# A change to a kernel

A Trainium2 kernel in Tile for eight cores. Each change is traced through the code before it is run; then its result is given, and at the end why.

## The reference

~~~python
import numpy as np
import jax
import jax.numpy as jnp
def _softmax(x, axis=-1):
    return jax.nn.softmax(x, axis=axis)
def _gelu(x):
    return jax.nn.gelu(x, approximate=True)
def _silu(x):
    return jax.nn.silu(x)
def _sigmoid(x):
    return jax.nn.sigmoid(x)
def _layernorm(x, axis=-1, eps=1e-05):
    m = jnp.mean(x, axis=axis, keepdims=True)
    v = jnp.var(x, axis=axis, keepdims=True)
    return (x - m) / jnp.sqrt(v + eps)
def _scatter_add(tgt, idx, src, axis=0):
    return tgt.at[idx].add(src)
def _segment_sum(src, seg, n):
    return jax.ops.segment_sum(src, seg, n)
kernel_name = 'mk_hybrid_d1_jaxref_r8_02353d'
def setup_float32(seed: int=0):
    np.random.seed(seed)
    _w = jnp.asarray
    def _L0_attn_a_setup():
        import jax, jax.numpy as jnp
        import numpy as np
        B, L, D_MODEL, D_STATE = (8, 512, 128, 64)
        key = jax.random.key(0)
        k1, k2, k3, k4 = jax.random.split(key, 4)
        u = jax.random.normal(k1, (B, L, D_MODEL), dtype=jnp.float32)
        A_log = jnp.log(jnp.arange(1, D_STATE + 1, dtype=jnp.float32))
        D = jax.random.normal(k2, (D_MODEL,), dtype=jnp.float32)
        C_re = jax.random.normal(k3, (D_MODEL, D_STATE), dtype=jnp.float32)
        C_im = jax.random.normal(k4, (D_MODEL, D_STATE), dtype=jnp.float32)
        log_dt = jnp.log(jnp.full((D_MODEL,), 0.01, dtype=jnp.float32))
        return {'u': u, 'A_log': A_log, 'D': D, 'C_re': C_re, 'C_im': C_im, 'log_dt': log_dt}
    _L0_attn_a_in = _L0_attn_a_setup()
    def _L0_attn_b_setup():
        import math
        import jax, jax.numpy as jnp
        import numpy as np
        N_EMBD = 128
        N_HEAD = 16
        N_QUERY_SETS = 4
        B, T = (8, 128)
        key = jax.random.key(0)
        kx, kw1, kw2 = jax.random.split(key, 3)
        C = N_EMBD
        x = jax.random.normal(kx, (B, T, C), dtype=jnp.float32)
        W_attn = jax.random.normal(kw1, ((N_QUERY_SETS + 2) * C, C), dtype=jnp.float32) * (1.0 / math.sqrt(C))
        W_proj = jax.random.normal(kw2, (C, N_QUERY_SETS * C), dtype=jnp.float32) * (1.0 / math.sqrt(N_QUERY_SETS * C))
        return {'x': x, 'W_attn': W_attn, 'W_proj': W_proj}
    _L0_attn_b_in = _L0_attn_b_setup()
    def _L0_ffn_setup():
        import jax, jax.numpy as jnp
        import numpy as np
        D_MODEL = 128
        NUM_EXPERTS = 8
        TOP_K = 2
        B, S = (4, 256)
        key = jax.random.key(0)
        ks = jax.random.split(key, 7)
        scale_in = 1.0 / np.sqrt(D_MODEL)
        scale_hid = 1.0 / np.sqrt(2 * D_MODEL)
        return {'x': jax.random.normal(ks[0], (B, S, D_MODEL), dtype=jnp.float32), 'Wg': jax.random.normal(ks[1], (D_MODEL, NUM_EXPERTS), dtype=jnp.float32) * scale_in, 'bg': jnp.zeros((NUM_EXPERTS,), dtype=jnp.float32), 'W1': jax.random.normal(ks[2], (NUM_EXPERTS, D_MODEL, 2 * D_MODEL), dtype=jnp.float32) * scale_in, 'b1': jnp.zeros((NUM_EXPERTS, 2 * D_MODEL), dtype=jnp.float32), 'W2': jax.random.normal(ks[3], (NUM_EXPERTS, 2 * D_MODEL, D_MODEL), dtype=jnp.float32) * scale_hid, 'b2': jnp.zeros((NUM_EXPERTS, D_MODEL), dtype=jnp.float32)}
    _L0_ffn_in = _L0_ffn_setup()
    _d = {'L0_attn_a_u': _L0_attn_a_in['u'], 'L0_attn_a_A_log': _L0_attn_a_in['A_log'], 'L0_attn_a_D': _L0_attn_a_in['D'], 'L0_attn_a_C_re': _L0_attn_a_in['C_re'], 'L0_attn_a_C_im': _L0_attn_a_in['C_im'], 'L0_attn_a_log_dt': _L0_attn_a_in['log_dt'], 'L0_attn_b_W_attn': _L0_attn_b_in['W_attn'], 'L0_attn_b_W_proj': _L0_attn_b_in['W_proj'], 'L0_ffn_Wg': _L0_ffn_in['Wg'], 'L0_ffn_bg': _L0_ffn_in['bg'], 'L0_ffn_W1': _L0_ffn_in['W1'], 'L0_ffn_b1': _L0_ffn_in['b1'], 'L0_ffn_W2': _L0_ffn_in['W2'], 'L0_ffn_b2': _L0_ffn_in['b2']}
    _x0 = _d['L0_attn_a_u']
    _d['L0_attn_a_u'] = jax.random.normal(jax.random.fold_in(jax.random.key(0), 1), (16, 256, 128), dtype=_x0.dtype)
    del _x0
    return _d
def reference_float32(L0_attn_a_u, L0_attn_a_A_log, L0_attn_a_D, L0_attn_a_C_re, L0_attn_a_C_im, L0_attn_a_log_dt, L0_attn_b_W_attn, L0_attn_b_W_proj, L0_ffn_Wg, L0_ffn_bg, L0_ffn_W1, L0_ffn_b1, L0_ffn_W2, L0_ffn_b2):
    def _L0_attn_a_ref(u, A_log, D, C_re, C_im, log_dt):
        import jax, jax.numpy as jnp
        import numpy as np
        B, L, D_MODEL, D_STATE = (8, 512, 128, 64)
        L_ = u.shape[1]
        dt = jnp.exp(log_dt)
        A = -jnp.exp(A_log)
        t = jnp.arange(L_, dtype=u.dtype)
        at = dt[:, None, None] * A[None, None, :] * t[None, :, None]
        K = jnp.einsum('mn,mln->ml', C_re, jnp.exp(at))
        u_f = jnp.fft.rfft(u.transpose(0, 2, 1), n=2 * L_)
        k_f = jnp.fft.rfft(K, n=2 * L_)
        y = jnp.fft.irfft(u_f * k_f, n=2 * L_)[..., :L_]
        return y.transpose(0, 2, 1) + u * D
    def _L0_attn_b_ref(x, W_attn, W_proj):
        import math
        import jax, jax.numpy as jnp
        import numpy as np
        N_EMBD = 128
        N_HEAD = 16
        N_QUERY_SETS = 4
        B, T = (8, 128)
        Bz, Tz, C = x.shape
        hd = C // N_HEAD
        scale = 1.0 / math.sqrt(hd)
        qkv = x @ W_attn.T
        parts = jnp.split(qkv, N_QUERY_SETS + 2, axis=-1)
        k = parts[-2].reshape(Bz, Tz, N_HEAD, hd).transpose(0, 2, 1, 3)
        v = parts[-1].reshape(Bz, Tz, N_HEAD, hd).transpose(0, 2, 1, 3)
        causal = jnp.tril(jnp.ones((Tz, Tz), dtype=bool))
        outs = []
        for g in range(N_QUERY_SETS):
            q = parts[g].reshape(Bz, Tz, N_HEAD, hd).transpose(0, 2, 1, 3)
            att = jnp.einsum('bhqd,bhkd->bhqk', q, k) * scale
            att = jnp.where(causal, att, -jnp.inf)
            att = jax.nn.softmax(att, axis=-1)
            y = jnp.einsum('bhqk,bhkd->bhqd', att, v)
            outs.append(y.transpose(0, 2, 1, 3).reshape(Bz, Tz, C))
        combined = jnp.concatenate(outs, axis=-1)
        return combined @ W_proj.T
    def _L0_ffn_ref(x, Wg, bg, W1, b1, W2, b2):
        import jax, jax.numpy as jnp
        import numpy as np
        D_MODEL = 128
        NUM_EXPERTS = 8
        TOP_K = 2
        B, S = (4, 256)
        Bb, Ss, D = x.shape
        E = Wg.shape[1]
        xf = x.reshape(-1, D)
        logits = xf @ Wg + bg
        probs = jax.nn.softmax(logits, axis=-1)
        w, idx = jax.lax.top_k(probs, TOP_K)
        w = w / jnp.sum(w, axis=-1, keepdims=True)
        comb = jnp.sum(jax.nn.one_hot(idx, E, dtype=xf.dtype) * w[..., None], axis=1)
        h = jax.nn.relu(jnp.einsum('nd,edh->enh', xf, W1) + b1[:, None, :])
        y = jnp.einsum('enh,ehd->end', h, W2) + b2[:, None, :]
        out = jnp.einsum('end,ne->nd', y, comb)
        return out.reshape(Bb, Ss, D)
    x = L0_attn_a_u
    x = x + _L0_attn_a_ref(_layernorm(x, axis=-1), L0_attn_a_A_log, L0_attn_a_D, L0_attn_a_C_re, L0_attn_a_C_im, L0_attn_a_log_dt)
    x = x + _L0_ffn_ref(_layernorm(x, axis=-1), L0_ffn_Wg, L0_ffn_bg, L0_ffn_W1, L0_ffn_b1, L0_ffn_W2, L0_ffn_b2)
    x = x + _L0_attn_b_ref(_layernorm(x, axis=-1), L0_attn_b_W_attn, L0_attn_b_W_proj)
    x = x + _L0_ffn_ref(_layernorm(x, axis=-1), L0_ffn_Wg, L0_ffn_bg, L0_ffn_W1, L0_ffn_b1, L0_ffn_W2, L0_ffn_b2)
    return x
_drawn_inputs = setup_float32
def setup_float32(seed=0):
    import zlib
    import numpy as np
    out = dict(_drawn_inputs(seed))
    spreads = {'L0_attn_a_log_dt': (-4.605170249938965, 0.2),
     'L0_ffn_bg': (0.0, 0.8),
     'L0_ffn_b1': (0.0, 0.8),
     'L0_ffn_b2': (0.0, 0.8)}
    factors = {}
    for name, (base, spread) in spreads.items():
        noise = np.random.default_rng([zlib.crc32(name.encode()), seed]).standard_normal(out[name].shape)
        drawn = base * np.exp(spread * noise) if base else spread * noise
        out[name] = jnp.asarray(drawn.astype(out[name].dtype))
    for name, factor in factors.items():
        out[name] = (out[name] * factor).astype(out[name].dtype)
    return out
def setup_inputs():
    return {k: jnp.asarray(v).astype(jnp.bfloat16) for k, v in setup_float32(0).items()}
def reference(**inputs):
    out = reference_float32(**{k: v.astype(jnp.float32) for k, v in inputs.items()})
    return jax.tree.map(lambda v: v.astype(jnp.bfloat16), out)
~~~

## The kernel

This version passes the check below. Parts that the changes do not touch are left out, as marked.

~~~python
import math
import ml_dtypes
import numpy as np
import concourse.bass as bass
import concourse.tile as tile
from concourse import mybir
BF = mybir.dt.bfloat16
F32 = mybir.dt.float32
U32 = mybir.dt.uint32
I32 = mybir.dt.int32
PEAK = 38.0
ACT = mybir.ActivationFunctionType
ALU = mybir.AluOpType
AX = mybir.AxisListType
PE = mybir.EngineType.PE
ENG = mybir.EngineType
bf16 = ml_dtypes.bfloat16
def input_shard_spec():
    return {"L0_attn_a_u": (("core_a", "core_b", "hbm"), None, None)}
def _tables():
    k = np.arange(256)[:, None].astype(np.float64)
    l = np.arange(256)[None, :].astype(np.float64)
# ... lines 23 to 29 left out
    fk = np.tile(fk[None], (4, 1, 1)).reshape(128, 8 * 512)
# ... lines 31 to 43 left out
    py = (p[:, None] == p[None, :] - 16) * (1 - low)[None, :]
# ... lines 45 to 47 left out
def kernel(tc: tile.TileContext, ins: dict, outs: list) -> None:
# ... lines 49 to 56 left out
    with tc.sbuf_pool(name="const", bufs=1) as cp, tc.sbuf_pool(name="work", bufs=1) as wp:
        alog = cp.tile([128, 1], BF, name="alog")
        for h, q in enumerate((nc.scalar, nc.gpsimd)):
            q.dma_start(alog[64 * h:64 * h + 64, :], ins["L0_attn_a_A_log"][:].unsqueeze(1))
        ldt = cp.tile([128, 128], BF, name="ldt")
        nc.sync.dma_start(ldt[:], ins["L0_attn_a_log_dt"][:].partition_broadcast(128))
        nc.scalar.preload_act_table_set("natural_log_exp_and_others")
        xx = cp.tile([128, 2, 2, 128], BF, name="xx")
        nc.sync.dma_start(xx[:].rearrange("p b c m -> p b (c m)"), x_in.rearrange("b (p c) m -> p b (c m)", c=2))
        x = [xx[:, b] for b in range(2)]
        cdup = cp.tile([128, 2, 64], BF, name="cdup")
        nc.scalar.dma_start(cdup[:], ins["L0_attn_a_C_re"][:, :].unsqueeze(1).to_broadcast([128, 2, 64]))
        bfc = cp.tile([128, 640], BF, name="bfc")
# ... lines 70 to 75 left out
        cs = cp.tile([128, 2, 2, 256], BF, name="cs")
        nc.scalar.dma_start(cs[:], cs_d[:, :].rearrange("p (l c k) -> p l c k", l=2, c=2))
        fk = cp.tile([128, 4, 8, 128], BF, name="fk")
        fkv = fk_d[:, :].rearrange("p (c b k) -> p c b k", b=8, c=4)
        nc.sync.dma_start(fk[:, 2:4], fkv[:, 2:4])
        f32c = cp.tile([128, 38], F32, name="f32c")
# ... lines 82 to 87 left out
        dbc = cp.tile([128, 128], BF, name="dbc")
        nc.sync.dma_start(dbc[:], ins["L0_attn_a_D"][:].partition_broadcast(128))
        wa = cp.tile([128, 6, 128], BF, name="wa")
        nc.sync.dma_start(wa[:], ins["L0_attn_b_W_attn"].rearrange("(s o) c -> o s c", o=128))
        wpr = cp.tile([128, 4, 128], BF, name="wpr")
        nc.sync.dma_start(wpr[:], ins["L0_attn_b_W_proj"].rearrange("c (s k) -> c s k", s=4))
        wgr = cp.tile([128, 8], BF, name="wgr")
        nc.sync.dma_start(wgr[:], ins["L0_ffn_Wg"][:, :])
        wgb = cp.tile([128, 8], BF, name="wgb")
        nc.sync.dma_start(wgb[:], ins["L0_ffn_Wg"][127, :].partition_broadcast(128))
        wg = cp.tile([128, 2, 8], BF, name="wg")
        nc.gpsimd.memset(wg[:, 1, :], 0.0)
        nc.sync.dma_start(wg[127:128, 0, :], ins["L0_ffn_bg"][:].unsqueeze(0))
        w1r = cp.tile([128, 8, 256], BF, name="w1r")
        nc.sync.dma_start(w1r[0:127], ins["L0_ffn_W1"][:, 0:127, :].rearrange("e d h -> d e h"))
        w1l = cp.tile([128, 8, 256], BF, name="w1l")
        nc.sync.dma_start(w1l[:], ins["L0_ffn_W1"][:, 127, :].partition_broadcast(128))
        w1 = cp.tile([128, 8, 256], BF, name="w1")
        nc.sync.dma_start(w1[127:128], ins["L0_ffn_b1"][:, :].unsqueeze(0))
        w2 = cp.tile([128, 16, 128], BF, name="w2")
        nc.sync.dma_start(w2[:], ins["L0_ffn_W2"].rearrange("e (c p) d -> p (e c) d", p=128))
        b2 = cp.tile([8, 128], BF, name="b2")
        nc.sync.dma_start(b2[:], ins["L0_ffn_b2"][:, :])
        jv = wp.tile([128, 40], F32, name="jv")
        nc.gpsimd.iota(jv[:, 0:32], [[-8, 32]], base=0, channel_multiplier=0, allow_small_or_imprecise_dtypes=True)
        nc.gpsimd.iota(jv[:, 32:40], [[-1, 8]], base=0, channel_multiplier=0, allow_small_or_imprecise_dtypes=True)
        eps = wp.tile([128, 1], F32, name="eps")
        nc.vector.memset(eps[:], 1e-5)
        warm = wp.tile([128, 512], BF, name="warm")
        nc.vector.memset(warm[:], 0.0)
        unit = wp.tile([128, 512], BF, name="unit")
        nc.gpsimd.memset(unit[:], 1.0)
        kd = wp.tile([128, 8, 4, 32], BF, name="kd")
        nc.vector.memset(kd[:, :, :, 16:32], 0.0)
        vmt = [wp.tile([128, 2, 544], BF, name="vm%d" % b) for b in range(2)]
        vzt = [wp.tile([128, 2, 544], BF, name="vz%d" % b) for b in range(2)]
        vm = [t_[:, :, 0:512].rearrange("p t (j x) -> p t j x", j=4) for t_ in vmt]
        vz = [t_[:, :, 0:512].rearrange("p t (j x) -> p t j x", j=4) for t_ in vzt]
        xnc = {n: wp.tile([128, 2, 128], BF, name=n + "xn") for n in ("m1a", "m1b", "m2a", "m2b")}
        def ln_bn(src, pfx):
            st = wp.tile([128, 2, 6], F32, name=pfx + "st")
            for t in range(2):
                nc.vector.bn_stats(st[:, t, :], src[:, t, :])
            return st
        def ln_aggr(st, pfx):
            mv = wp.tile([128, 2, 2], F32, name=pfx + "mv")
            for t in range(2):
                nc.vector.bn_aggr(mv[:, t, :], st[:, t, :])
            return mv
        def ln_stats(src, pfx):
            return ln_aggr(ln_bn(src, pfx), pfx)
        def ln_rstd(mv, pfx):
            rs = wp.tile([128, 2], F32, name=pfx + "rs")
            nc.scalar.activation(rs[:], mv[:, :, 1], ACT.Ln, bias=eps[:])
            nc.scalar.activation(rs[:], rs[:], ACT.Exp, scale=-0.5)
            return rs
        half = wp.tile([128, 2, 2], F32, name="half")
        nc.vector.memset(half[:, 0], 0.5)
        nc.vector.memset(half[:, 1], -0.5)
        sd, ri = {}, {}
        def center(src, xn, mv):
            for t in range(2):
                r = nc.vector.tensor_scalar(xn[:, t, 0:127], src[:, t, 0:127], mv[:, t, 0:1], None, ALU.subtract)
            return r
        def spread(mv, xn, pfx, bg):
            sd[pfx] = wp.tile([128, 2], F32, name=pfx + "sd")
            ri[pfx] = wp.tile([128, 2], F32, name=pfx + "ri")
            lv = wp.tile([128, 2], F32, name=pfx + "lv")
            col = xn[:, :, 127:128].rearrange("p t o -> p (t o)")
            if bg:
                nc.vector.tensor_scalar(lv[:], mv[:, :, 1], 1e-5, None, ALU.add)
                nc.gpsimd.tensor_tensor(sd[pfx][:], lv[:], half[:, 0], ALU.pow)
                nc.gpsimd.tensor_copy(col, sd[pfx][:])
                nc.gpsimd.tensor_tensor(ri[pfx][:], lv[:], half[:, 1], ALU.pow)
            else:
                nc.scalar.activation(lv[:], mv[:, :, 1], ACT.Ln, bias=eps[:])
                nc.scalar.activation(col, lv[:], ACT.Exp, scale=0.5)
                nc.scalar.activation(sd[pfx][:], lv[:], ACT.Exp, scale=0.5)
                nc.scalar.activation(ri[pfx][:], lv[:], ACT.Exp, scale=-0.5)
        def pool_rstd(mv, pfx):
            rs = wp.tile([128, 2], F32, name=pfx + "rs")
            nc.vector.tensor_scalar(rs[:], mv[:, :, 1], 1e-5, None, ALU.add)
            nc.gpsimd.tensor_tensor(rs[:], rs[:], half[:, 1], ALU.pow)
            return rs
        def ln_apply(eng, src, dst, mv, rs, m=128):
            for t in range(2):
                r = eng.tensor_scalar(dst[:, t, 0:m], src[:, t, 0:m], mv[:, t, 0:1], rs[:, t:t + 1],
                                  ALU.subtract, ALU.mult)
            return r
        def layernorm(src, dst, pfx, m=128):
            mv = ln_stats(src, pfx)
            ln_apply(nc.vector, src, dst, mv, ln_rstd(mv, pfx), m)
        k1 = wp.tile([128, 4, 128], BF, name="k1")
        x1 = [wp.tile([128, 2, 128], F32, name="x1_%d" % b) for b in range(2)]
        xta1 = wp.tile([128, 256], BF, name="m1axt")
        wpz = wp.tile([128, 2, 4, 128], BF, name="wpz")
        wat = wp.tile([128, 6, 128], BF, name="wat")
        wpt = wp.tile([128, 4, 128], BF, name="wpt")
        with tc.psum_pool(name="ps_k", bufs=1) as pk, tc.manual_schedule(engines={PE, ENG.DVE, ENG.Activation, ENG.Pool}):
            kf = pk.tile([128, 4, 128], F32, name="kf")
            def heat(n):
                for i in range(4 * n):
                    nc.tensor.matmul(kf[:, i % 4], lhsT=warm[:, 0:128], rhs=warm[:, 0:128], start=True, stop=True)
            heat(8)
            nega = wp.tile([128, 1], F32, name="nega")
            dtg = wp.tile([128, 16, 4], F32, name="dtg")
# ... lines 194 to 198 left out
            ar1 = wp.tile([128, 64, 32], F32, name="ar1")
            ar2 = wp.tile([128, 64, 8], F32, name="ar2")
            dtf = dtg[:].rearrange("p g m -> p (g m)").unsqueeze(2)
            e1 = wp.tile([128, 16, 128], BF, name="e1")
            e2 = wp.tile([128, 64, 8], BF, name="e2")
            e2c = wp.tile([128, 16, 4, 8], BF, name="e2c")
            u = wp.tile([128, 2, 2, 128], BF, name="u")
            def ar1_part(eng, q):
                s = slice(16 * q, 16 * q + 16)
                eng.tensor_tensor(ar1[:, s, :], dtf[:, s].to_broadcast([128, 16, 32]),
                                  jv[:, 0:32].unsqueeze(1).to_broadcast([128, 16, 32]), ALU.mult)
            def e1_part(q):
                nc.scalar.activation(e1[:].rearrange("p g x -> p (g x)")[:, 512 * q:512 * q + 512],
                                     ar1[:, 16 * q:16 * q + 16, :].rearrange("p s a -> p (s a)"), ACT.Exp, scale=nega[:])
# ... lines 213 to 223 left out
            ct0 = pk.tile([128, 128], BF, name="tpw")
            nc.tensor.transpose(ct0[:], cdup[:].rearrange("p h n -> p (h n)"), ident)
            heat(8)
            cts = wp.tile([128, 16, 4], BF, name="cts")
# ... lines 228 to 238 left out
            ub = wp.tile([128, 2, 4, 128], BF, name="ub")
            def fwd(b):
                up = pk.tile([128, 4, 128], F32, name="up%d" % b)
                for c in range(4):
                    for lc in range(2):
                        nc.tensor.matmul(up[:, c], lhsT=cs[:, lc, c // 2, (c % 2)::2],
                                         rhs=u[:, b, lc, :], start=(lc == 0), stop=(lc == 1))
                nc.scalar.copy(ub[:, b], up[:])
            for h in range(2):
                ps = slice(64 * h, 64 * h + 64)
                kp = pk.tile([128, 16, 4, 8], F32, name="kp", bufs=2)
# ... lines 250 to 261 left out
            wgd = wp.tile([128, 8], F32, name="wgd")
            pa = [wp.tile([128, 4, 128], BF, name="pa%d" % b) for b in range(2)]
            pb = [wp.tile([128, 4, 128], BF, name="pb%d" % b) for b in range(2)]
            yy = [wp.tile([128, 4, 128], BF, name="yy%d" % b) for b in range(2)]
            dbw = wp.tile([128, 128], F32, name="dbw")
            nc.vector.tensor_scalar(dbw[:], dbc[:], 1.0 / 256, None, ALU.mult)
            kfc = [pk.tile([128, 128], F32, name="kp", bufs=2) for _ in range(2)]
# ... lines 269 to 281 left out
            wps = pk.tile([128, 4, 128], F32, name="up0")
            wpv = wps[:].rearrange("p a b -> p (a b)").bitcast(BF)
            wps2 = pk.tile([128, 4, 128], BF, name="tpw")
# ... lines 285 to 291 left out
            yps = []
            def conv(b, yp):
                for lc in range(2):
                    nc.tensor.matmul(yp[:, lc], lhsT=ident, rhs=x[b][:, lc, :], start=True, stop=False)
                    for c in range(4):
                        nc.tensor.matmul(yp[:, lc], lhsT=cs[:, c % 2, c // 2, lc::2], rhs=yy[b][:, c],
                                         start=False, stop=(c == 3))
                return yp
            for b in range(2):
# ... lines 301 to 314 left out
                        nc.tensor.transpose(wps2[:, t, :], xnc["m1a"][:, t, :], ident)
# ... lines 316 to 320 left out
                if b == 0:
                    yps.append(conv(b, pk.tile([128, 2, 128], F32, name="yp0")))
# ... lines 323 to 329 left out
            for b in range(2):
# ... lines 331 to 334 left out
                for z in range(2):
                    for lo in (16, 256):
                        nc.gpsimd.memset(vzt[b][64 * z:64 * z + 64, z, lo:lo + 272].rearrange("p (j y) -> p j y", j=2)
                                         [:, :, 0:128].rearrange("p j (c e) -> p j c e", c=4)[:, :, :, 0:8], 1.0)
        every = [wp.tile([128, 8, 256], BF, name="every%d" % b) for b in range(2)]
        mine = [wp.tile([128, 2, 128], BF, name="mine%d" % b) for b in range(2)]
        x2 = [wp.tile([128, 2, 128], F32, name="x2_%d" % b) for b in range(2)]
        x3 = [wp.tile([128, 2, 128], F32, name="x3_%d" % b) for b in range(2)]
        scale = 1.0 / math.sqrt(8.0)
        with tc.psum_pool(name="ps", bufs=1, reuse_waits="tile") as pp, tc.manual_schedule(engines={PE}):
            def bank(name, shape=(128, 512), dt=F32, tag="a"):
                return pp.tile(list(shape), dt, tag=tag, name=name, bufs=2 if tag == "a" else 1)
            def big(name, shape):
                return pp.tile(list(shape), F32, tag="st", name=name, bufs=2)
            def heat2(n):
                hb = big("heat", (128, 2, 512))
                for i in range(n):
                    nc.tensor.matmul(hb[:, i % 2], lhsT=warm[:, 0:128], rhs=warm[:], start=True, stop=True)
            def after(inst, prev):
                tc.add_manual_dep(inst.ins, prev.ins.name, mybir.DependencyInfo(
                    mybir.DependencyClass.NoSync, mybir.DependencyReason.DATA), reason="order")
            applied = {}
            tail = []
            def ln_transpose(src, pfx, bg, xn=None, mv=None, split=False, hot=0):
                mv = mv or ln_stats(src, pfx)
                if xn is not None:
                    applied[pfx] = center(src, xn, mv)
                    spread(mv, xn, pfx, bg)
                else:
                    xn = wp.tile([128, 2, 128], BF, name=pfx + "xn")
                    rs = pool_rstd(mv, pfx) if bg or pfx == "at0" else ln_rstd(mv, pfx)
                    if split:
                        yield
                    applied[pfx] = ln_apply(nc.vector, src, xn, mv, rs)
                if hot:
                    heat2(hot)
                for i in range(2 if pfx == "m2a" else 3 * bg):
                    if pfx == "m2a":
                        hb = bank("hz")
                        nc.tensor.matmul(hb[:], lhsT=warm[:, 0:128], rhs=warm[:], start=True, stop=True)
                    yield
                xt = wp.tile([128, 256], BF, name=pfx + "xt")
                tp = bank(pfx + "tp", (128, 2, 128), BF)
                for t in range(2):
                    nc.tensor.transpose(tp[:, t, :], xn[:, t, :], ident)
                if pfx == "m2b":
                    heat2(2)
                dst = xt[:].rearrange("p (m t) -> p t m", t=2)
                if bg or pfx == "at0":
                    applied[pfx + "xt"] = nc.vector.tensor_copy(dst, tp[:])
                else:
                    nc.scalar.copy(dst, tp[:])
                yield
                return xt
            def moe(xs, xo, pfx, bg, alt=False):
# ... lines 390 to 400 left out
                def hidden(g, half=None):
                    if half is None:
                        hp = big(pfx + "hp", (128, 2, 2, 256))
                        h = wp.tile([128, 2, 2, 256], BF, name="h", bufs=4)
                        for i in range(2):
                            for c in range(2):
                                nc.tensor.matmul(hp[:, i, c], lhsT=w1[:, 2 * g + i, c * 128:c * 128 + 128], rhs=xt[:],
                                                 start=True, stop=True)
                        if (pfx, g) == ("m1a", 0):
                            nc.scalar.activation(h[:, 0], hp[:, 0], ACT.Relu)
                            nc.vector.tensor_scalar(h[:, 1], hp[:, 1], 0.0, None, ALU.max)
                        elif alt:
                            for i in range(2):
                                nc.scalar.activation(h[:, i], hp[:, i], ACT.Relu)
                        else:
                            nc.scalar.activation(h[:], hp[:], ACT.Relu)
                        hs[g] = h
                        return
                    if not half:
                        hs[g] = wp.tile([128, 2, 2, 256], BF, name="h", bufs=4)
                    hp = bank(pfx + "hp", (128, 2, 256))
                    for c in range(2):
                        nc.tensor.matmul(hp[:, c], lhsT=w1[:, 2 * g + half, c * 128:c * 128 + 128], rhs=xt[:],
                                         start=True, stop=True)
                    if (bg and not tail) or (half and not bg):
                        nc.vector.tensor_scalar(hs[g][:, half], hp[:], 0.0, None, ALU.max)
                    else:
                        nc.scalar.activation(hs[g][:, half], hp[:], ACT.Relu)
                def scale_act(g):
                    tm = wp.tile([128, 4, 128], BF, name="tm", bufs=6)
                    y = ys.pop(g)
                    for i in range(2):
                        for t in range(2):
                            nc.scalar.activation(tm[:, 2 * i + t], y[:, i, t], ACT.Copy, scale=comb[:, 2 * g + i, t:t + 1])
                    ts[g] = tm
                def outp(g):
                    tag = "v%d" % (g - 2) if alt and g > 1 else "v1" if not alt and not bg and g == 3 else "a"
                    y = bank(pfx + "y", (128, 2, 2, 128), tag=tag)
                    h = hs.pop(g)
                    for i in range(2):
                        for t in range(2):
                            for c in range(2):
                                nc.tensor.matmul(y[:, i, t, :], lhsT=h[:, i, c, t::2],
                                                 rhs=w2[:, 4 * g + 2 * i + c, :], start=(c == 0), stop=(c == 1))
                    ys[g] = y
                def scale_y(g):
                    tm = wp.tile([128, 4, 128], BF, name="tm", bufs=6)
                    r = nc.vector.tensor_tensor(tm[:], ys.pop(g)[:].rearrange("p i t m -> p (i t) m"),
                                            comb[:, 2 * g:2 * g + 2, :].rearrange("p e t -> p (e t)").unsqueeze(2)
                                            .to_broadcast([128, 4, 128]), ALU.mult)
                    ts[g] = tm
                    applied[pfx + "tm"] = r
                if split:
                    hidden(0, 0)
                    hidden(0, 1)
                m8 = wp.tile([128, 2, 8], F32, name=pfx + "m8")
                ix = wp.tile([128, 2, 8], U32, name=pfx + "ix")
                for t in range(2):
                    nc.vector.max(m8[:, t, :], sm[:, t, :])
                ed = wp.tile([128, 2], F32, name=pfx + "ed")
                nc.vector.tensor_tensor(ed[:], m8[:, :, 1], m8[:, :, 0], ALU.subtract)
                nc.vector.tensor_tensor(ed[:], ed[:], ri[pfx][:], ALU.mult)
                if not bg:
                    nc.scalar.activation(ed[:], ed[:], ACT.Exp)
                for t in range(2):
                    nc.vector.max_index(ix[:, t, :], m8[:, t, :], sm[:, t, :])
                ixf = wp.tile([128, 2, 2], F32, name=pfx + "ixf")
                nc.vector.tensor_copy(ixf[:], ix[:, :, 0:2])
                oh = wp.tile([128, 2, 2, 8], F32, name=pfx + "oh")
# ... lines 470 to 493 left out
                sp = wp.tile([128, 2], F32, name=pfx + "sp")
                nc.vector.scalar_tensor_tensor(sp[:], ed[:], 1.0, sd[pfx][:], ALU.add, ALU.mult)
                w01 = wp.tile([128, 2], F32, name=pfx + "w01")
                nc.vector.reciprocal(w01[:], sp[:])
                tw = wp.tile([128, 2, 8], F32, name=pfx + "tw")
# ... lines 499 to 502 left out
                comb = wp.tile([128, 8, 2], F32, name=pfx + "comb")
                nc.vector.tensor_tensor(comb[:].rearrange("p e t -> p t e"), tw[:],
                                        w01[:].unsqueeze(2).to_broadcast([128, 2, 8]), ALU.mult)
                cbb = wp.tile([128, 2, 8], BF, name=pfx + "cbb")
                nc.vector.tensor_tensor(cbb[:], comb[:].rearrange("p e t -> p t e"),
                                        sd[pfx][:].unsqueeze(2).to_broadcast([128, 2, 8]), ALU.mult)
                def comb_t():
                    ctp = bank(pfx + "ctp", (8, 2, 128), BF, tag="a" if bg or alt else "v1")
                    for t in range(2):
                        nc.tensor.transpose(ctp[:, t, :], cbb[:, t, :], ident)
                    cbt = wp.tile([8, 2, 128], BF, name=pfx + "cbt")
                    nc.vector.tensor_copy(cbt[:], ctp[:])
                    return cbt
                def acc_b2():
                    for t in range(2):
                        nc.tensor.matmul(acc[:, t], lhsT=cbt[:, t, :], rhs=b2[:], start=(t == 0), stop=False,
                                         skip_group_check=True)
                def pair(k, a, b):
                    if (a, b) == (0, 1):
                        r = wp.tile([128, 4, 128], BF, name="tm", bufs=6)
                        nc.gpsimd.tensor_tensor(r[:], ts[a][:], ts[b][:], ALU.add)
                        ts[k] = r
                def acc_g(g):
                    for i in range(2):
                        nc.tensor.matmul(acc[:].rearrange("p t m -> p (t m)"), lhsT=ident,
                                         rhs=ts[g][:, 2 * i:2 * i + 2].rearrange("p t m -> p (t m)"),
                                         start=False, stop=(g == 3 and i == 1), skip_group_check=True)
                if bg:
                    for g in range(3):
                        yield
# ... lines 533 to 553 left out
                else:
# ... lines 555 to 561 left out
                    yield
                    cbt = comb_t()
                    outp(1)
                    scale_y(1)
                    if not alt:
                        outp(2)
                    yield
                    if alt:
                        outp(2)
                        scale_y(2)
# ... lines 572 to 576 left out
                    acc = bank(pfx + "acc", (128, 2, 128), tag="a" if alt else "v0")
                    if not alt:
                        scale_act(2)
                        outp(3)
# ... lines 581 to 583 left out
                    yield
                    if not alt:
                        acc_g(1)
                    acc_g(2)
                    yield
                    acc_g(3)
                r = nc.vector.tensor_tensor(xo[:], xs[:], acc[:], ALU.add)
                if bg and "m2b" in applied:
                    after(r, applied["m2b"])
                yield
            xta = {}
# ... lines 595 to 599 left out
            def diag(ap):
                return ap.rearrange("p (j y) -> p j y", j=4)[:, :, 0:128].rearrange(
                    "p j (c e) -> p j c e", c=4)[:, :, :, 0:8]
            def prep(b, bg):
                pfx = "at%d" % b
                xt = yield from ln_transpose(x2[b], pfx, bg, split=not bg)
                xta[b] = xt
                xz = wp.tile([128, 2, 64], BF, name="xz%d" % b)
                nc.gpsimd.tensor_copy(xz[:], xt[:].rearrange("p (c h m) -> p c h m", c=2, h=2)[:, :, 0, :])
                qt[b] = wp.tile([128, 4, 256], BF, name="qt%d" % b)
                kt[b] = wp.tile([128, 8, 256], BF, name="kt%d" % b)
                kb = kbs[b] = wp.tile([128, 256], BF, name="kb%d" % b)
                kp = bank("kps", (128, 256), tag="a" if bg else "v0")
                nc.tensor.matmul(kp[:], lhsT=wat[:, 4, :], rhs=xt[:], start=True, stop=True)
                def q_mm(sp):
                    qp = bank("qps", (128, 2, 256))
                    for s in range(2):
                        nc.tensor.matmul(qp[:, s], lhsT=wat[:, 2 * sp + s, :], rhs=xt[:], start=True, stop=True)
                    return qp
                if bg:
                    nc.vector.tensor_copy(kb[:], kp[:])
                    nc.vector.tensor_copy(qt[b][:, 0:2], q_mm(0)[:])
                    for i in (0, 4):
                        nc.vector.tensor_scalar(kt[b][:, i, :], kb[:], hm[:, i:i + 1], None, ALU.mult)
                    yield
                    nc.vector.tensor_copy(qt[b][:, 2:4], q_mm(1)[:])
                    yield
                else:
                    nc.scalar.copy(qt[b][:, 0:2], q_mm(0)[:])
                    for i in (0, 4):
                        nc.vector.tensor_scalar(kt[b][:, i, :], kp[:], hm[:, i:i + 1], None, ALU.mult)
                    nc.scalar.copy(kb[:], kp[:])
                    yield
                    nc.vector.tensor_copy(qt[b][:, 2:4], q_mm(1)[:])
                for i in (1, 5):
                    nc.vector.tensor_scalar(kt[b][:, i, :], kb[:], hm[:, i:i + 1], None, ALU.mult)
                yield
                vp = bank("vps", (128, 3, 128))
                for t in range(2):
                    nc.tensor.matmul(vp[:, t, :], lhsT=xt[:, 128 * t:128 * t + 128], rhs=wat[:, 5, :], start=True, stop=True)
                nc.tensor.matmul(vp[:, 2, :], lhsT=xz[:].rearrange("p c m -> p (c m)"), rhs=wat[:, 5, :], start=True, stop=True)
                def heads(ap):
                    return ap.rearrange("p (c j d) -> p j c d", c=4, j=4)
                for t in range(2):
                    nc.vector.tensor_copy(diag(vmt[b][:, t]), heads(vp[:, t]))
                for z in range(2):
                    ps = slice(64 * z, 64 * z + 64)
                    prepped[b] = nc.vector.tensor_copy(diag(vzt[b][ps, z]), heads(vp[ps, 2]))
                for i in (2, 6, 3, 7):
                    nc.gpsimd.tensor_tensor(kt[b][:, i, :], kb[:], hm[:, i:i + 1].to_broadcast([128, 256]), ALU.mult)
                ctm[b] = wp.tile([128, 2, 4, 256], BF, name="ctm%d" % b)
                yield
            mx = wp.tile([128, 2, 2], F32, name="mx")
            def guard(b):
                with tc.high_priority(offset=-300):
                    r = nc.vector.tensor_reduce(mx[:, b, 0:1], qt[b][:], AX.XY, ALU.max, apply_absolute_value=True)
                after(r, prepped[1] if b else applied["m1btm"])
                with tc.high_priority(offset=-300):
                    r = nc.vector.tensor_reduce(mx[:, b, 1:2], kbs[b][:], AX.X, ALU.max, apply_absolute_value=True)
                after(r, prepped[1] if b else applied["m1btm"])
                yield
            flag = wp.tile([1, 1], I32, name="flag")
            def verdict():
                bd = wp.tile([128, 2], BF, name="bd")
# ... lines 664 to 669 left out
                pk_ = wp.tile([1, 1], F32, name="pk_")
# ... lines 671 to 674 left out
            def exact_attention(pending):
                nc.vector.tensor_copy(x3[0][:], x2[0][:])
                vt = [wp.tile([128, 2, 128], BF, name="vt%d" % b) for b in range(2)]
                ob = [wp.tile([128, 2, 512], BF, name="ob%d" % b) for b in range(2)]
# ... lines 679 to 684 left out
                with tc.For_i(0, 16, 1) as h:
                    for b in range(2):
                        km = wp.tile([128, 256], BF, name="km", bufs=2)
                        nc.vector.tensor_scalar(km[:], kbs[b][:], h16[:, bass.ds(h, 1)], None, ALU.mult)
                        with tc.For_i(0, 4, 1) as g:
                            for t in range(2):
# ... lines 691 to 693 left out
                                sm = wp.tile([128, 256], F32, name="ssm", bufs=2)
# ... lines 695 to 697 left out
                                nm = wp.tile([128, 4], F32, name="snm", bufs=2)
                                nc.vector.tensor_reduce(nm[:, 0:1], sm[:], AX.X, ALU.max)
                                nc.vector.tensor_scalar(nm[:, 1:2], nm[:, 0:1], -scale, None, ALU.mult)
                                pe_ = wp.tile([128, 256], BF, name="spe", bufs=2)
# ... lines 702 to 707 left out
                                ptt = wp.tile([128, 2, 128], BF, name="sptt", bufs=2)
# ... lines 709 to 715 left out
                with tc.For_i(0, 4, 1) as g:
                    for b in range(2):
                        for t in range(2):
                            tp = bank("sot", (128, 128), BF)
                            nc.tensor.transpose(tp[:], ob[b][:, t, bass.ds(g * 128, 128)], ident)
                            ot = wp.tile([128, 128], BF, name="sot_", bufs=2)
# ... lines 722 to 740 left out
            def scores(b, sp, j, pi):
                q2 = qt[b][:, 2 * sp:2 * sp + 2, :]
                if True:
                    cr = [(ci, slice(64 * ci, 64 * ci + 64), dict(skip_group_check=True, tile_position=(64 * ci, 0)))
                          for ci in range(2)]
                    if j < 4:
# ... lines 747 to 758 left out
                        pt = wp.tile([128, 2, 2, 256], BF, name="pt", bufs=10)
                    else:
# ... lines 761 to 773 left out
                        pt = wp.tile([128, 2, 4, 2, 64], BF, name="pt", bufs=10)
# ... lines 775 to 782 left out
            def pvs(b, sp, j, pts):
                if j == 0:
                    oacc[b, sp] = [pp.tile([128, 2, 256], F32, name="v%d" % t) for t in range(2)]
                bk = oacc[b, sp]
                def mm(i, kk, c, q, rhs, start, stop):
                    o = slice(32 * c, 32 * c + 32)
                    nc.tensor.matmul(bk[i][o, :, q], lhsT=kk[:, o], rhs=rhs, start=start, stop=stop,
                                     skip_group_check=True, tile_position=(0, 32 * c))
# ... lines 791 to 801 left out
                if j in (4, 3):
                    i = int(j == 3)
                    if i == 0:
                        late[:] = [wp.tile([128, 2, 256], BF, name="ob", bufs=4) for _ in range(2)]
# ... lines 806 to 812 left out
            def closing(pz, p2, p3):
                tail.append(1)
                sums = bank("sums", (128, 2, 256), tag="v0")
                nc.tensor.matmul(sums[:].rearrange("p s q -> p (s q)"), lhsT=perm[0],
                                 rhs=late[0][:].rearrange("p s q -> p (s q)"), start=True, stop=False,
                                 skip_group_check=True)
                def add(lhs, c, q, rhs, stop=False):
                    nc.tensor.matmul(sums[32 * c:32 * c + 32, :, q], lhsT=lhs, rhs=rhs, start=False, stop=stop,
                                     skip_group_check=True, tile_position=(0, 32 * c))
# ... lines 822 to 835 left out
            def finish(sums=None):
                while fin:
                    b, sp, ob, parts = fin.pop()
                    if True:
# ... lines 840 to 842 left out
                        rc = wp.tile([128, 2, 256], F32, name="rc", bufs=2)
                        rb = wp.tile([128, 2, 256], BF, name="rb", bufs=2)
# ... lines 845 to 856 left out
            onej = wp.tile([128, 160], BF, name="onej")
            onez = wp.tile([128, 2, 160], BF, name="onez")
# ... lines 859 to 899 left out
            def send(b):
                o = out.rearrange("(r b) (p c) m -> b p r (c m)", b=2, c=2)[b]
                cuts = (0, 128) if b == 0 else (0, 32, 64, 96, 128)
                parts = [slice(lo, up) for lo, up in zip(cuts, cuts[1:])]
                with tc.collective(replica_groups=[list(range(8))], shared_outs=[every[b][:]], sems=len(parts)) as cc:
                    for ps, sem in zip(parts, cc.sems):
                        cc.remote_dma_broadcast_einops(every[b][ps], mine[b][ps].rearrange("p t m -> p (t m)"),
                                                       remote_sem=sem, repeat="R p f -> S p R f")
                    for i, (ps, sem) in enumerate(zip(parts, cc.sems)):
                        cc.wait_inc(sem, 16, acquire=[every[b][ps]])
                        (nc.sync, nc.scalar)[i % 2].dma_start(o[ps], every[b][ps])
                yield
            def chain(*gs):
                for g in gs:
                    yield from g
            def run(g, n=10 ** 9):
                for _ in range(n):
                    try:
                        next(g)
                    except StopIteration:
                        return False
                return True
            def pause(n):
                for _ in range(n):
                    yield
            mA, mB = moe(x1[0], x2[0], "m1a", False), moe(x1[1], x2[1], "m1b", False, True)
            pA = prep(0, False)
            run(mA, 2)
            nc.vector.tensor_copy(x1[1][:], conv(1, bank("yp1", (128, 2, 128), tag="v0"))[:])
            for g, n in ((mA, 2), (mB, 1), (mA, 5), (mB, 2),
                         (pA, 1), (mB, 1), (pA, 1), (mB, 1), (pA, 1)):
                with tc.high_priority(offset=400 if g is pA else 0):
                    run(g, n)
            done = []
            def mark(g):
                yield from g
                done.append(1)
            bg1 = chain(pA, pause(1), mB, mark(prep(1, True)), guard(1), pause(1), verdict())
            bg2 = chain(pause(1), proj(0, (1,)), moe(x3[0], mine[0], "m2a", True))
            bg = bg1
            pp0 = proj(0, (0,))
            hz = bank("hz", (128, 512), tag="v1")
            for n, at in enumerate(attention((0, 1), 2)):
                if n == 1:
# ... lines 944 to 971 left out
~~~

## The check

Each version is built for the chip and then run in the instruction-level simulator with its race detector on. The run must end, and the outputs must be finite and agree with the reference within bounds. A version can fail by a data race, a semaphore race, a deadlock, NaN or inf, wrong values, a read of memory that it has not written, or a refusal by the build. The simulator fills memory that was never written with NaN and refuses most reads of bytes that still belong to an earlier tile. Tile gives a tile its slot at its first write; tiles of one tag take their slots in the order in which the code first writes them, while other ready work may be reordered; a deadlock over slots is found when the kernel is built.

## Change 1, to the kernel above

~~~diff
--- before.py
+++ after.py
@@ -141,6 +141,9 @@
             nc.scalar.activation(rs[:], mv[:, :, 1], ACT.Ln, bias=eps[:])
             nc.scalar.activation(rs[:], rs[:], ACT.Exp, scale=-0.5)
             return rs
+        def after(inst, prev):
+            tc.add_manual_dep(inst.ins, prev.ins.name, mybir.DependencyInfo(
+                mybir.DependencyClass.NoSync, mybir.DependencyReason.DATA), reason="order")
         half = wp.tile([128, 2, 2], F32, name="half")
         nc.vector.memset(half[:, 0], 0.5)
         nc.vector.memset(half[:, 1], -0.5)
@@ -156,9 +159,9 @@
             col = xn[:, :, 127:128].rearrange("p t o -> p (t o)")
             if bg:
                 nc.vector.tensor_scalar(lv[:], mv[:, :, 1], 1e-5, None, ALU.add)
-                nc.gpsimd.tensor_tensor(sd[pfx][:], lv[:], half[:, 0], ALU.pow)
-                nc.gpsimd.tensor_copy(col, sd[pfx][:])
-                nc.gpsimd.tensor_tensor(ri[pfx][:], lv[:], half[:, 1], ALU.pow)
+                r = nc.gpsimd.tensor_tensor(col, lv[:], half[:, 0], ALU.pow)
+                after(nc.gpsimd.tensor_tensor(ri[pfx][:], lv[:], half[:, 1], ALU.pow), r)
+                nc.gpsimd.tensor_tensor(sd[pfx][:], lv[:], ri[pfx][:], ALU.mult)
             else:
                 nc.scalar.activation(lv[:], mv[:, :, 1], ACT.Ln, bias=eps[:])
                 nc.scalar.activation(col, lv[:], ACT.Exp, scale=0.5)
@@ -350,22 +353,25 @@
                 hb = big("heat", (128, 2, 512))
                 for i in range(n):
                     nc.tensor.matmul(hb[:, i % 2], lhsT=warm[:, 0:128], rhs=warm[:], start=True, stop=True)
-            def after(inst, prev):
-                tc.add_manual_dep(inst.ins, prev.ins.name, mybir.DependencyInfo(
-                    mybir.DependencyClass.NoSync, mybir.DependencyReason.DATA), reason="order")
             applied = {}
+            res = {}
             tail = []
             def ln_transpose(src, pfx, bg, xn=None, mv=None, split=False, hot=0):
                 mv = mv or ln_stats(src, pfx)
                 if xn is not None:
+                    if bg:
+                        spread(mv, xn, pfx, bg)
                     applied[pfx] = center(src, xn, mv)
-                    spread(mv, xn, pfx, bg)
+                    if not bg:
+                        spread(mv, xn, pfx, bg)
                 else:
                     xn = wp.tile([128, 2, 128], BF, name=pfx + "xn")
                     rs = pool_rstd(mv, pfx) if bg or pfx == "at0" else ln_rstd(mv, pfx)
                     if split:
                         yield
                     applied[pfx] = ln_apply(nc.vector, src, xn, mv, rs)
+                    if pfx == "at0":
+                        after(nc.vector.tensor_copy(x2[0][:], src[:]), applied[pfx])
                 if hot:
                     heat2(hot)
                 for i in range(2 if pfx == "m2a" else 3 * bg):
@@ -450,6 +456,10 @@
                                             .to_broadcast([128, 4, 128]), ALU.mult)
                     ts[g] = tm
                     applied[pfx + "tm"] = r
+                pre = pfx == "m1a"
+                if pre:
+                    acc = bank(pfx + "acc", (128, 2, 128), tag="v0")
+                    nc.vector.tensor_copy(acc[:], xs[:])
                 if split:
                     hidden(0, 0)
                     hidden(0, 1)
@@ -515,7 +525,7 @@
                     return cbt
                 def acc_b2():
                     for t in range(2):
-                        nc.tensor.matmul(acc[:, t], lhsT=cbt[:, t, :], rhs=b2[:], start=(t == 0), stop=False,
+                        nc.tensor.matmul(acc[:, t], lhsT=cbt[:, t, :], rhs=b2[:], start=(t == 0 and not pre), stop=False,
                                          skip_group_check=True)
                 def pair(k, a, b):
                     if (a, b) == (0, 1):
@@ -574,7 +584,8 @@
                         outp(3)
                         scale_y(3)
                         yield
-                    acc = bank(pfx + "acc", (128, 2, 128), tag="a" if alt else "v0")
+                    if not pre:
+                        acc = bank(pfx + "acc", (128, 2, 128), tag="a" if alt else "v0")
                     if not alt:
                         scale_act(2)
                         outp(3)
@@ -587,6 +598,10 @@
                     acc_g(2)
                     yield
                     acc_g(3)
+                if pre:
+                    res[pfx] = acc
+                    yield
+                    return
                 r = nc.vector.tensor_tensor(xo[:], xs[:], acc[:], ALU.add)
                 if bg and "m2b" in applied:
                     after(r, applied["m2b"])
@@ -602,14 +617,14 @@
                     "p j (c e) -> p j c e", c=4)[:, :, :, 0:8]
             def prep(b, bg):
                 pfx = "at%d" % b
-                xt = yield from ln_transpose(x2[b], pfx, bg, split=not bg)
+                xt = yield from ln_transpose(x2[b] if bg else res["m1a"], pfx, bg, split=not bg)
                 xta[b] = xt
                 xz = wp.tile([128, 2, 64], BF, name="xz%d" % b)
                 nc.gpsimd.tensor_copy(xz[:], xt[:].rearrange("p (c h m) -> p c h m", c=2, h=2)[:, :, 0, :])
                 qt[b] = wp.tile([128, 4, 256], BF, name="qt%d" % b)
                 kt[b] = wp.tile([128, 8, 256], BF, name="kt%d" % b)
                 kb = kbs[b] = wp.tile([128, 256], BF, name="kb%d" % b)
-                kp = bank("kps", (128, 256), tag="a" if bg else "v0")
+                kp = bank("kps", (128, 256), tag="a" if bg else "v1")
                 nc.tensor.matmul(kp[:], lhsT=wat[:, 4, :], rhs=xt[:], start=True, stop=True)
                 def q_mm(sp):
                     qp = bank("qps", (128, 2, 256))
@@ -925,8 +940,8 @@
             mA, mB = moe(x1[0], x2[0], "m1a", False), moe(x1[1], x2[1], "m1b", False, True)
             pA = prep(0, False)
             run(mA, 2)
-            nc.vector.tensor_copy(x1[1][:], conv(1, bank("yp1", (128, 2, 128), tag="v0"))[:])
-            for g, n in ((mA, 2), (mB, 1), (mA, 5), (mB, 2),
+            nc.vector.tensor_copy(x1[1][:], conv(1, bank("yp1", (128, 2, 128)))[:])
+            for g, n in ((mA, 3), (mB, 1), (mA, 4), (mB, 2),
                          (pA, 1), (mB, 1), (pA, 1), (mB, 1), (pA, 1)):
                 with tc.high_priority(offset=400 if g is pA else 0):
                     run(g, n)
~~~

### Trace

1. Hunks in order.
   - `after` moves above `spread`.
   - Background `spread` writes `col` straight from a Pool pow, then `ri`, then `sd = lv*ri`.
   - `res` is new. `spread` precedes `center` when `bg`. For at0, `x2[0]` is copied from `src`.
   - For m1a, `acc` (tag v0, 256 fp32 columns) is taken early and filled by `nc.vector.tensor_copy(acc[:], xs[:])`.
   - `acc_b2` loses its `start` for m1a, and the later `acc` allocation is skipped.
   - m1a ends with `res[pfx] = acc` and no final add.
   - `prep(0)` takes `res["m1a"]`, and `kps` moves from v0 to v1.
   - `yp1` moves from v0 to a, and the run counts change from 2,5 to 3,4.

2. `spread`. Let lv = var+eps. Old: sd = lv^0.5, col = bf16(sd), ri = lv^-0.5. New: col = bf16(lv^0.5), ri the same, sd = lv·lv^-0.5 = lv^0.5. The values match to rounding. `col` is a [128,2] SBUF view with step 128, and `lv` and `half` are SBUF, so Pool touches no PSUM. `ri` is written before `sd` reads it, and Tile supplies the wait that GpSimd read-after-write needs. `tc` is the kernel argument, so the moved `after` resolves.

3. Order of `center` and `spread`. `center` writes columns 0:127 and `spread` writes 127:128. They are disjoint and both precede the transpose of `xn`. `mv` is ready before both. Nothing changes here.

4. Does `res["m1a"]` exist when pA first runs? The generator body evaluates it at pA's first `next`. mA gets 2 trips, then 3, then 4, making 9; before, 2+2+5 also made 9. The old tail was add, then `yield`; the new tail sets `res`, then yields, so the yield count is the same. The earlier code needed `x2[0]` written by the same point, so the key is present.

5. Reads of `acc` by at0. `ln_stats` runs bn_stats on `src[:, t, :]` from PSUM, one tensor input on VectorE, which is legal. `ln_apply` is a tensor_scalar with one PSUM tensor and SBUF pointer scalars. The `x2[0]` copy comes after it and gives later readers of `x2[0]` their bytes under that name. The fp32 write to `acc` meets the 4-byte rule.

6. Slots. v0 order is now: m1a acc, then the attention tiles. at0's reads of acc come before those tiles are written. kps joins v1 after ctp and the g == 3 `y`, whose reader `scale_y(3)` or its counterpart is issued before pA starts; `hz` is allocated later. `yp1` in tag a has two slots and is read at once by the DVE copy to `x1[1]`, after `run(mA, 2)` and before mB's first step. The printed order shows no cycle. Banks: a 2, st 2×2, v0 1, v1 1, total 8, unchanged.

7. Accumulation onto `acc`. The first PE write is now `nc.tensor.matmul(acc[:, t], lhsT=cbt[:, t, :], rhs=b2[:], start=(t == 0 and not pre), ...)`, giving `start=False` for t=0 and t=1. `acc_g` also has `start=False`, and 1, 2 and 3 follow. So no matmul of this tile carries start. Before the change, the t=0 start cleared the bank's bits, t=1 overwrote, and x1 was added afterwards by `tensor_tensor`. Question: do the written bits under columns 0:256 stand set when the b2 matmul arrives? The Trainium skill's page "PSUM — Partial Sum Buffer" says VectorE writes neither set nor clear them, that a matmul without start overwrites where the bit is clear, and that only a zero seed is safe either way.

8. State of the bank before. The `ps_k` pool used kf, tpw, up0, up1, two kp and yp0, seven banks among the printed tags.
   - If v0 sits on kf: the last heat matmul of a round, `kf[:, 3]` with start=True, clears the whole 2 KiB and sets only columns 384:512. Columns 0:256 are clear.
   - If on up1: c=3, lc=0 starts and clears; only 384:512 are set.
   - If on yp0: lc=1 starts and clears; 128:256 are set and 0:128 clear, so x1 is lost for token half t=0.
   - If on tpw: by the same page, 2-byte transposes clear the bits and do not set them.
   - up0 ends with transposes through a bf16 view. kp ends with `kfc` tiles of 128 columns, so at most 128 columns can be set if nothing later wrote more.
   On the kf, up1, yp0 and tpw banks, at least half of 0:256 is clear; kp is similar on what is printed. A bank left untouched would keep the initial state, which is all set after `nrt_init`.

9. Could a new matmul in pool `ps` set them? The conv that used to write v0 has moved to tag a, and `heat2` writes tag st. m1a's acc is the first v0 tile, so nothing in `ps` writes that bank before the seed. Placement of v0 among the eight banks is the one unseen matter; lines 390 to 400 are also left out.

10. Effect. With clear bits, t=0 becomes comb·b2 instead of x1 + comb·b2, and later `acc_g` adds correctly onto it. The residual x1[0] then vanishes from x2[0] for those columns. All values stay finite, and x1 is of the order of the layer's output, so the layernorm, attention and x3 that follow differ far beyond bf16 rounding. Tile orders the DVE seed, the PE writes and the DVE reads of the bank, so no race precedes this.

11. Weighing. The Pool pow, the generator counts, the tag moves and the PSUM reads close. The nonzero VectorE seed under matmuls without start stays open, and it fails on most bank placements; it survives only if v0 lands on a bank whose bits are all set over 0:256. The forecast is finite wrong values from a lost residual in batch 0, with a pass possible only through that placement or bit state.

Verdict before the run: it gives wrong values (chance of passing: 36 in 100).

### Result

The version gave wrong values.

~~~text
AssertionError: relative error 6.977028e-01 > 2e-2
assert 0.6977027692035984 < 0.02
~~~

## Trying a fix

Steps 7, 8 and 10 found the fault behind the relative error 0.6977 against 0.02: clear bits under `acc` let the unstarted `b2` matmuls overwrite the `x1[0]` seed. The repair sets those bits by a matmul before `tensor_copy` writes the seed.

~~~diff
--- before.py
+++ after.py
@@ -460,4 +460,6 @@
                 if pre:
                     acc = bank(pfx + "acc", (128, 2, 128), tag="v0")
+                    nc.tensor.matmul(acc[:].rearrange("p t m -> p (t m)"), lhsT=warm[:, 0:128], rhs=warm[:, 0:256],
+                                     start=True, stop=True, skip_group_check=True)
                     nc.vector.tensor_copy(acc[:], xs[:])
                 if split:
~~~

One zero matmul with `start=True` sets the bits of all 256 columns on 128 partitions. VectorE then replaces the zeros with fp32 `x1[0]` and leaves the bits alone, so `acc_b2` and `acc_g` add onto it. Tile orders the three writers through `acc`, and no bank is added. The remaining risks are a wait on the bank's earlier user in the fixed TensorE order and a second value fault hidden by the first; both look small. Chance of passing: 85 in 100.

The patched version passed the check.

The pass confirms that clear written bits lost the seed. The patch cures the fault: after the zero matmul the seed and the `b2` product add up. The patched version was not run on a chip. The change stays whole, at the price of one more TensorE instruction and of the seed's wait for it. Keeping `start=(t == 0)` and adding `xs` at the end would also serve, but would give up the seeding.

## Why change 1 failed

The Trainium skill's page "PSUM — Partial Sum Buffer" gives the rule: VectorE writes leave the written bits alone, and a matmul without start overwrites where the bit is clear. Before the change, the start at t=0 and the final `tensor_tensor` add of `xs` kept the residual out of the bits' reach.

A chip would be harmed too wherever it finds bits under the seed clear: the page measures the same overwrite on clear bits, with no error raised. The printed lines do not show which bank `acc` takes, and on a chip a bank that this kernel has not touched keeps the bits that earlier work left.

The trace in hindsight. Step 7 decided it, with steps 8 to 10 giving the mechanism. Step 6 is false in "v0 order is now: m1a acc, then the attention tiles": m1b runs with `alt` set, so `outp(2)` takes its `y` from v0 as well (and `outp(3)` from v1), and the list leaves that tile out. The omission does not touch the fault, since on the printed lines m1a's `acc` is still the first v0 tile. Its bank count of 8 is right.

Step 8 rested on unseen lines (the uses of kp, kfc and up0) and on a guess at which bank v0 takes; the results settle that bits were clear under at least part of 0:256, not which part. The patched version keeps the Pool pow, the `yp1` and `kps` tags and the run counts, so those doubts close for this check.

To carry over. When a PSUM accumulator is seeded with nonzero data by VectorE and its first matmul loses start, check that an earlier matmul set the written bits over every seeded column in each seeded partition quadrant, and that no start in the same bank and quadrant leaves any of them clear before that first matmul.
